# A change to a kernel

A Trainium2 kernel in raw Bass. Each change is traced through the code before it is run; then its result is given, and at the end why.

## The inputs

The reference program's inputs, by name, type and shape:

~~~text
L0_attn_x: float32 [2, 1024, 512]
L0_attn_Wq: float32 [512, 512]
L0_attn_bq: float32 [512]
L0_attn_Wk: float32 [128, 512]
L0_attn_bk: float32 [128]
L0_attn_Wv: float32 [128, 512]
L0_attn_bv: float32 [128]
L0_attn_Wo: float32 [512, 512]
L0_attn_bo: float32 [512]
L0_ffn_gate_w: float32 [1408, 512]
L0_ffn_up_w: float32 [1408, 512]
L0_ffn_down_w: float32 [512, 1408]
L0_ffn_gate_s: float32 [1408]
L0_ffn_up_s: float32 [1408]
L0_ffn_down_s: float32 [512]
~~~

## The kernel

This version passes the check below. Parts that the changes do not touch are left out, as marked.

~~~python
import itertools
from contextlib import ExitStack
import numpy as np
import concourse.bass as bass
import concourse.mybir as mybir
F32 = mybir.dt.float32
F32R = mybir.dt.float32r
BF16 = mybir.dt.bfloat16
ALU = mybir.AluOpType
ACT = mybir.ActivationFunctionType
AX = mybir.AxisListType
B, T, D = 2, 1024, 512
# ... lines 13 to 15 left out
NG = B * NKV
# ... lines 17 to 24 left out
        self.sem, self.v, self.after = sem, 0, {}
    def next(self, key=None, n=1):
        self.v += n
        self.after[key] = self.v
        return self.sem, n
# ... lines 30 to 47 left out
def post_ln_layer(nc, xT_d, x_d, wqk_d, wv_d, bqk_d, bv_d, wo_d, bo_d, wf_d, gs_d, us_d, ds_d,
# ... lines 49 to 54 left out
    with ExitStack() as ctx:
# ... lines 56 to 72 left out
        nmx = sb("nmx", [128, 2, 32])
# ... lines 74 to 135 left out
        PSA = ctx.enter_context(nc.psum_tensor("PSA", [128, 4, 512], F32))
# ... lines 137 to 178 left out
            + [f"wf{i}" for i in range(FI)] + ["wo2", "wo3"]))
        parts_out = counts_of("parts_out", range(2))
        swapped_in = counts_of("swapped_in", range(2))
        rows_in = counts_of("rows_in", range(3))
        max_in = counts_of("max_in", range(3))
        max_out = counts_of("max_out", range(2))
        num_out = counts_of("num_out", range(2))
        num_in = counts_of("num_in", range(2))
        den_in, rec_out, rec_in = count("den_in"), count("rec_out"), count("rec_in")
        x1_out = counts_of("x1_out", range(1, 4))
        x1_in = counts_of("x1_in", range(1, 4))
        out_out = counts_of("out_out", range(2))
        wr_in = {(i, p): count(f"wr_in{i}_{p}") for i in range(FI) for p in range(2)}
        pe_first, pe_pick = count("pe_first"), count("pe_pick")
        pe_proj, pe_val, pe_max = count("pe_proj"), count("pe_val"), count("pe_max")
        pe_score, pe_pv, pe_out = count("pe_score"), count("pe_pv"), count("pe_out")
        pe_flag, pe_turn, pe_gate, pe_down = count("pe_flag"), count("pe_turn"), count("pe_gate"), count("pe_down")
        act_ev, act_hi, act_pick = count("act_ev"), count("act_hi"), count("act_pick")
        act_split, act_exp, act_pv = count("act_split"), count("act_exp"), count("act_pv")
        act_silu, act_h, act_x, act_parts = count("act_silu"), count("act_h"), count("act_x"), count("act_parts")
        dve_const, dve_rope, dve_lo, dve_pick = count("dve_const"), count("dve_rope"), count("dve_lo"), count("dve_pick")
        dve_val, dve_ms, dve_rec = count("dve_val"), count("dve_ms"), count("dve_rec")
        dve_max = counts_of("dve_max", range(3))
        dve_y, dve_st, dve_x1, dve_flag = count("dve_y"), count("dve_st"), count("dve_x1"), count("dve_flag")
        dve_gate, dve_h, dve_x, dve_z = count("dve_gate"), count("dve_h"), count("dve_x"), count("dve_z")
        dve_out, dve_turn, dve_parts = count("dve_out"), count("dve_turn"), count("dve_parts")
        pool_ms = count("pool_ms")
        pool_one, pool_cs, pool_rope = count("pool_one"), count("pool_cs"), count("pool_rope")
        pool_split, pool_xb, pool_at = count("pool_split"), count("pool_xb"), count("pool_at")
        pool_low, pool_ve, pool_add = count("pool_low"), count("pool_ve"), count("pool_add")
        U = 16 * NG
        SPLIT = U - 12
        HELD = 4 * FI - KEPT
        stream = [(n, qt, g) for n in range(NG) for qh in range(2) for qt in range(4 * qh, 4 * qh + 4)
                  for g in (2, 0, 3, 1)]
        jobs = [(0, 1), (0, 2), (0, 3), (1, 4), (1, 0), (1, 1), (1, 2), (1, 3)]
        project_at = {(1, 10): 2, (4, 10): 3, (5, 2): 4, (6, 2): 5, (8, 2): 6, (8, 10): 7}
        rope_end = {(0, 2): (0, "h0"), (0, 4): (0, "h1"), (0, 5): (0, "out"),
                    (0, 6): (1, "rope"), (0, 10): (1, "h0"), (0, 12): (1, "h1"), (0, 13): (1, "out")}
        for at_u, j in project_at.items():
            u0 = 16 * at_u[0] + at_u[1] + 8
            rope_end.update({divmod(u0, 16): (j, "h0"), divmod(u0 + 2, 16): (j, "h1"), divmod(u0 + 3, 16): (j, "out")})
        values_at = (2, 10)
        out_at = {(10, 2): 0, (10, 10): 1, (11, 2): 2, (11, 10): 3}
        norm_at = {(10, 10): 0, (11, 2): 1, (11, 10): 2}
        recip_at = {(2, 13): 0, (4, 13): 1, (6, 5): 2, (8, 5): 3, (10, 5): 4, (12, 5): 5, (14, 5): 6}
        divide_at = {divmod(16 * n + v + 6, 16): kc for (n, v), kc in recip_at.items()}
        gather_at = {(n, {0: 13}.get(n, 5)): n + 2 for n in range(NG - 2)}
        x_at = {(part // 2, 8 * (part % 2)): (0, part) for part in range(4)}
        x_at.update({(2 + part // 2, 5 + 8 * (part % 2)): (1, part) for part in range(4)})
        ffn_at, low_at = {}, {}
        for i in range(FI):
            ffn_at.setdefault(divmod((181, 184, 189, 192, 204, 205, 207, 209, 221, 223, 228)[i], 16), []).append(i)
            low_at.setdefault(divmod(180 + 8 * (1, 1, 2, 3, 4, 4, 5, 5, 6, 6, 7)[i], 16), []).append(i)
        before_flag = 508
        crosswise = (0, 2, 1, 3)
        def p_index(c):
            return c % NP_ if c < 4 * SPLIT else (c + 4) % (NP_ - 1)
        p_user, p_before = {}, {}
        for c in range(4 * U):
            p_before[c] = p_user.get(p_index(c))
            p_user[p_index(c)] = c
# ... lines 241 to 247 stand in the diff
            return hh >= 1
        def apart(hh):
            return 1 <= hh < 2 * NG - 1
        def low_max(hh):
            return (pool_ms if apart(hh) else dve_ms).at(("low", hh))
        def whole(hh):
            if joined(hh):
                return [dve_ms.at(("join", hh))]
            return [dve_max[slot_of(k)].at(k) for k in last_steps(hh)]
        def slot_pair(s):
            return PSA[:, 2 * s:2 * s + 2, :] if s < 2 else PS2[:, 0:2, :]
        score_bank = {}
        for c in range(4 * SPLIT):
            score_bank[c] = len(score_bank) % 3
        oldest = len(score_bank)
        last_ring = [oldest % 3, (oldest + 1) % 3, (oldest + 2) % 3, 4, 5]
        for i, (u, g) in enumerate(itertools.product(range(SPLIT, U), crosswise)):
            score_bank[4 * u + g] = last_ring[i % 5]
        def score_tile(i):
            return PS2[:, i, :] if i < 3 else PSA[:, i - 4, :]
        def free_banks(u):
            last = score_bank[4 * u + 1]
            return (last + 1) % 3, last
        def ffn_slots(x):
            if x:
                order = [("turn", 0), ("turn", 1), 0, 1, *range(3, FI + 6), ("out", 0), ("out", 1), FI + 6,
                         ("out", 2), ("out", 3), *range(FI + 7, 4 * FI)]
            else:
                order = [("turn", 0), ("turn", 1)]
                for q in range(4 * FI):
                    tb, i = divmod(q, FI)
                    order += [q, *([("out", 2 * q - 6), ("out", 2 * q - 5)] if q in (3, 4) else ())]
                    order += [("turn", 2 * tb + 2 + (i == 6))] if i in (4, 6) and tb < 3 else []
            slots = {what: (513 + j) % 2 for j, what in enumerate(order)}
            if x:
                slots["turn", 1] = slots["turn", 0]
            return slots
        def stays(x):
            return HELD if x else 4 * FI - 2
        def gate_pairs(x, tb, i, j, k):
            if x:
                return [(wr[i][j][:, 128 * k:128 * k + 128], t[:, k, :]) for t in x1Tx[tb % 2]]
            return [(wf[:, i, j, 128 * k:128 * k + 128], x1Tf[tb % 2][:, k, :])]
        def gate_bank(x, q, j):
            if x and q == 2:
                return PS2[:, score_bank[4 * U - 3 + j], :]
            return PSA[:, 2 * ffn_slots(x)[q] + j, :]
        def fill_series():
            return {u: 2 for u in range(U - 8, U)}
        def steps_done(u):
            return min(2 * LEAD + 16 + 2 * (u + 1), len(stream))
        def tensor(e):
            w = Once(e)
            bank_free, slot_free = [None] * 6, [None] * 3
            first_half_free = [None] * 3
            def clear(point):
                if point:
                    w.wait_ge(*point)
            def product(ps, b, m, h, k, first, last, done=None):
                if b == 0 and m in (0, 4):
                    w.wait_ge(*landed[f"wq{m}"].at())
                    w.wait_ge(*landed[f"xT{h}{k}"].at())
# ... lines 310 to 335 left out
            def project_half(j, h, i, ks):
                b, m = jobs[j]
                clear(bank_free[i])
# ... lines 339 to 341 left out
                if ks[-1] == KT - 1:
                    bank_free[i] = act_ev.at((b, m, h))
            def value_rows(b, t, i, ks=range(KT)):
# ... lines 345 to 351 left out
                clear(bank_free[i])
# ... lines 353 to 355 left out
                if t % 4 == 3 and k == KT - 1:
                    op.then_inc(*pe_val.next((b, h)))
                    bank_free[i] = dve_val.at((b, h))
            def maxima_half(j):
                if j >= 2 * len(stream):
                    return
                k, h = divmod(j, 2)
                n, qt, g = stream[k]
                s = slot_of(k)
                clear(first_half_free[s] if h == 0 and first_half_free[s] else slot_free[s])
# ... lines 366 to 376 left out
                if h == 1:
                    op.then_inc(*pe_max.next(k))
                    slot_free[s] = dve_max[s].at(k)
                    first_half_free[s] = dve_max[s].at((k, 0)) if by_halves(k) else None
            def scores(u, g):
                n, v = divmod(u, 16)
                qh, kt = divmod(v, 8)
                c = 4 * u + g
                i = score_bank[c]
                clear(bank_free[i])
                w.wait_ge(*max_in[n % 3].at(2 * n + qh))
                if n == 0:
                    for point in first_rows[qh]:
                        w.wait_ge(*point)
                else:
                    w.wait_ge(*rows_in[n % 3].at(n))
                rows = slice(64 * (g // 2), 64 * (g // 2) + NC_ + 2)
                e.matmul(score_tile(i), Kt[n % 3][rows, 128 * kt:128 * kt + 128],
                         Qt[n % 3][rows, g % 2, 512 * qh:512 * qh + 512], start=True, stop=True).then_inc(*pe_score.next(c))
                bank_free[i] = act_exp.at(c)
            def weigh(u, half=None):
                n, v = divmod(u, 16)
                kt = v % 8
                b, kv = divmod(n, NKV)
                if kt == 0:
                    w.wait_ge(*dve_val.at((b, 1)))
                    if u == 0:
                        clear(bank_free[3])
                    else:
                        w.wait_ge(*act_pv.at(u // 8 - 1))
                o = vo + ((b * 8 + kt) * NKV + kv) * 17
                cols = slice(0, 512) if half is None else slice(256 * half, 256 * half + 256)
                for g in range(4):
                    c = 4 * u + g
                    w.wait_ge(*act_exp.at(c))
                    op = e.matmul(PV[32 * g:32 * g + 32, cols], Bn[:, o:o + 32], Pb[p_index(c)][:, cols],
                                  start=(kt == 0), stop=(kt == 7 and half != 0), tile_position=(0, 32 * g))
                if half != 0:
                    op.then_inc(*pe_pv.next(u))
# ... lines 416 to 440 left out
            def flag_sum():
                s = before_flag % 2
                clear(slot_free[s])
                w.wait_ge(*dve_flag.at("max"))
                w.wait_ge(*dve_const.at())
                e.matmul(slot_pair(s)[0:1, 0, 0:1], lowb[:, :], ones[:, :], start=True, stop=True).then_inc(*pe_flag.next())
                slot_free[s], first_half_free[s] = dve_flag.at("flag"), None
            def turn_rows(x, tb, pair):
                s = ffn_slots(x)["turn", 2 * tb + pair]
                ps = slot_pair(s)
                b, t2 = tb // 2, 2 * (tb % 2) + pair
                clear(slot_free[s])
                w.wait_ge(*dve_x1.at((x and b == 1, b, t2)))
                w.wait_ge(*landed["id"].at())
                for j in range(2):
                    for k in range(KT):
                        op = e.transpose(ps[:, j, 128 * k:128 * k + 128], x1[b][:, 2 * t2 + j, 128 * k:128 * k + 128],
                                         ident[:, :])
                op.then_inc(*pe_turn.next((x, tb, pair)))
                slot_free[s] = (dve_x if x else act_x).at(("turn", tb, pair))
            def gate_products(x, q, first, last):
                tb, i = divmod(q, FI)
                if first == 0 and not (x and q == 2):
                    clear(slot_free[ffn_slots(x)[q]])
                if first == 0:
                    if x and tb:
                        w.wait_ge(*dve_x.at(("x", tb, 1)))
                        w.wait_ge(*dve_x.at(("x", tb, 3)))
                    else:
                        for pair in range(2):
                            w.wait_ge(*(dve_x if x else act_x).at(("turn", tb, pair)))
                    if x:
                        w.wait_ge(*wr_in[i, 0].at())
                steps = [(j, k, m) for j in range(2) for k in range(KT) for m in range(2 if x else 1)]
                for j, k, m in steps[first:last]:
                    if x and q == 2 and (k, m) == (0, 0):
                        w.wait_ge(*act_exp.at(4 * U - 3 + j))
                    v, t = gate_pairs(x, tb, i, j, k)[m]
                    op = e.matmul(gate_bank(x, q, j), v, t, start=(k == 0 and m == 0),
                                  stop=(k == KT - 1 and m == (1 if x else 0)))
                if last >= len(steps):
                    op.then_inc(*pe_gate.next((x, q)))
                    if not (x and q == 2):
                        slot_free[ffn_slots(x)[q]] = dve_gate.at((x, q))
            def down_tile(x, q, t, done):
                i = q % FI
                w.wait_ge(*(dve_h if x else dve_gate).at((x, q)))
                if x:
                    w.wait_ge(*wr_in[i, 1].at())
                    pairs = [(v[:, 128 * t:128 * t + 128], wr[i][2][:, :]) for v in h_parts(q)]
                else:
                    pairs = [(hTf[q % 3][:, 128 * t:128 * t + 128], wf[:, i, 2, :])]
                for m, (v, t_) in enumerate(pairs):
                    end = m == len(pairs) - 1
                    op = e.matmul(bank(t), v, t_, start=(i == 0 and m == 0), stop=(i == FI - 1 and end))
                if done:
                    op.then_inc(*done)
            def down(x, q):
                tb, i = divmod(q, FI)
                if q == 0:
                    w.wait_ge(*act_exp.at(4 * U - 1))
                    w.wait_ge(*act_pv.at(2 * NG - 1))
                    if x:
                        w.wait_ge(*dve_gate.at((x, 2)))
                for t in range(4):
                    if i == 0 and tb > 0:
                        w.wait_ge(*dve_z.at((x, "scale", tb - 1, t)))
                    down_tile(x, q, t, pe_down.next((x, q)) if t == 3 else None)
            def feed_forward(x):
                series = fill_series() if x else {}
                done = 0
                bank_free[4], bank_free[5] = first_half_free[0], slot_free[0]
                for u in range(SPLIT, U):
                    for g in crosswise:
                        scores(u, g)
                    if x and u in (SPLIT, SPLIT + 2):
                        turn_rows(x, 0, (u - SPLIT) // 2)
                    for _ in range(series.get(u, 0)):
                        gate_products(x, 0, done, done + 1)
                        done += 1
                    weigh(u - 1)
                slot_free[0], first_half_free[0] = bank_free[5], None
                if x:
                    gate_products(x, 1, 0, 4)
                weigh(U - 1)
                if x:
                    gate_products(x, 1, 4, 16)
                    gate_products(x, 2, 0, 16)
                    gate_products(x, 3, 0, 16)
                    down(x, 0)
                else:
                    for pair in range(2):
                        turn_rows(x, 0, pair)
                for q in range(2 if x else 0, 4 * FI):
                    tb, i = divmod(q, FI)
                    if not x or q >= 4:
                        gate_products(x, q, 0, 16 if x else 8)
                    first_out = FI + 5 if x else 3
                    if q in (first_out, first_out + 1):
                        for t2 in (2 * (q - first_out), 2 * (q - first_out) + 1):
                            s = ffn_slots(x)["out", t2]
                            out_project(x, 1, t2, [PSA[:, 2 * s + j, :] for j in range(2)], [slot_free[s], None])
                            slot_free[s] = dve_y.at((x, 1, 2 * t2 + 1))
                    if not x and i in (4, 6) and tb < 3:
                        turn_rows(x, tb + 1, (4, 6).index(i))
                    if 1 <= q <= stays(x):
                        down(x, q - 1)
                rows = range(stays(x), 4 * FI)
                order = [(t, q) for t in range(2) for q in rows[:-1]] + [(t, 4 * FI - 1) for t in range(2)]
                for t, q in order + [(t, q) for t in (2, 3) for q in rows]:
                    down_tile(x, q, t, pe_down.next((x, "last", t)) if q == 4 * FI - 1 else None)
            w.wait_ge(*pool_one.at("first"))
            for _ in range(2):
                e.matmul(PV[:, :], Vflat[:, 0:128], Vflat[:, 0:512], start=True, stop=True)
            fill(0, 0, 0, 1, 2, 3)
            fill(1, 0, 0, 1, 2, 3)
            fill(0, 1, 0, 1, 2, 3)
            fill(1, 1, 0)
            pick(0, 0, 0, PSA[:, 0, :], dve_lo.at((0, 0)))
            fill(1, 1, 1, 2, 3)
            value_rows(0, 0, 3, (0, 1))
            for a in range(2):
                pick(1, 0, 2 + 2 * a, bank(2 * a), dve_lo.at((1, 0)))
            pick(0, 1, 0, PSA[:, 1, :], dve_lo.at((0, 1)))
            first_rows = [[act_pick.at(("k", 1)), dve_pick.at(("k", 1)), act_pick.at(("q", 0, 0)), dve_pick.at(("q", 0, 1))],
                          [act_pick.at(("q", 1, 0)), act_pick.at(("q", 1, 1))]]
            value_rows(0, 0, 3, (2, 3))
            value_rows(0, 1, 3)
            w.wait_ge(*act_pick.at(("k", 1)))
            w.wait_ge(*dve_pick.at(("k", 1)))
            w.wait_ge(*act_ev.at(("first", 1, 1)))
            bank_free[2] = dve_pick.at(("q", 0, 1))
            halves = itertools.count()
            def advance(times):
                for _ in range(times):
                    maxima_half(next(halves))
            def pick_last(a):
                clear(bank_free[3])
                pick(1, 1, 2 + 2 * a, bank(3), pool_cs.at("lo"))
                bank_free[3] = act_pick.at(("q", 1, a))
            for k in range(8 + LEAD):
                advance(4)
                if k == 0:
                    value_rows(0, 2, 3)
                    value_rows(0, 3, 3)
                elif k < 3:
                    project_half(0, 0, 2, (2 * k - 2, 2 * k - 1))
                elif k == 3:
                    value_rows(0, 4, 2)
                    pick_last(0)
                elif k == 4:
                    value_rows(0, 5, 2)
                    value_rows(0, 6, 2)
                elif k == 5:
                    value_rows(0, 7, 2)
                    pick_last(1)
                else:
                    j, h = ((0, 1), (1, 0), (1, 1))[(k - 6) // 2]
                    project_half(j, h, (2, 3)[h], (2 * (k % 2), 2 * (k % 2) + 1))
            bank_free[0] = bank_free[1] = dve_max[2].at(20)
            def background(u):
                at_u, pair = divmod(u, 16), free_banks(u)
                if at_u in project_at:
                    for h, i in enumerate(pair):
                        project_half(project_at[at_u], h, i, (0, 1, 2, 3))
                if at_u == values_at:
                    for t in range(8):
                        value_rows(1, t, pair[t // 4])
                if at_u in out_at:
                    t2 = out_at[at_u]
                    out_project(False, 0, t2, [bank(i) for i in pair], [bank_free[i] for i in pair])
                    for j, i in enumerate(pair):
# ... lines 613 to 638 stand in the diff
                if at_u == (15, 2):
                    w.wait_ge(*dve_flag.at("flag"))
            v0 = [c.v for c in counts]
            start = dict(w.passed), list(bank_free), list(slot_free)
            low_bits = e.value_load(flag[0:1, 0:1])
            with e.If(low_bits < 1):
                feed_forward(True)
            for c, v in zip(counts, v0):
                c.v = v
            w.passed, bank_free[:], slot_free[:] = start
            with e.Else():
                feed_forward(False)
        def scalar(e):
            w = Once(e)
            def load(dst, src, name):
                e.dma_start(dst, src).then_inc(*landed[name].next(n=16))
            def evacuate_last():
                raw, qrot, _, _ = cols_of(1, 1)
                w.wait_ge(*pe_first.at((1, 1)))
                w.wait_ge(*landed["bqk"].at())
                e.activation(raw, PSA[:, 3, :], ACT.Identity, bias=bqk[:, 0:1]).then_inc(*act_ev.next(("first", 1, 1)))
            def swap_last():
                raw, qrot, _, _ = cols_of(1, 1)
                w.wait_ge(*act_ev.at(("first", 1, 1)))
                for p in (0, 64):
                    e.copy(qrot[64 - p:128 - p, :], raw[p:p + 64, :]).then_inc(*act_ev.next("swapped"))
            def round_first(i, h, point):
                w.wait_ge(*point)
                e.copy(hi_r[i][:, 512 * h:512 * h + 512], cols_of(i, h)[0]).then_inc(*act_hi.next(("first", i, h)))
            def place(dst, src, point, key):
                w.wait_ge(*point)
                e.copy(dst, src).then_inc(*act_pick.next(key))
            def round_w(m):
                w.wait_ge(*landed[f"wq{m}"].at())
                e.copy(wh0[m][:, :, :], wqk[:, m]).then_inc(*act_split.next(("w0", m)))
            def round_x(*js):
                for j in js:
                    h, k = divmod(j, KT)
                    w.wait_ge(*landed[f"xT{h}{k}"].at())
                    e.copy(xh0[j][:, :], xT[:, h, k, :]).then_inc(*act_split.next(("x0", h, k)))
            def evacuate_raw(j, h, i):
                b, m = jobs[j]
                w.wait_ge(*pe_proj.at((b, m, h)))
                w.wait_ge(*landed["bqk"].at())
                if j < 2:
                    w.wait_ge(*parts_out[j].at((0, (4, 0)[j])))
                    w.wait_ge(*pe_pick.at(((0, 1, 0), (1, 1, 4))[j]))
                else:
                    w.wait_ge(*parts_out[j % 2].at(jobs[j - 2]))
                e.activation(qraw[j % 2][:, 512 * h:512 * h + 512], bank(i), ACT.Identity, bias=bqk[:, m:m + 1]).then_inc(
                    *act_ev.next((b, m, h)))
            def round_half(j, h):
                c = slice(512 * h, 512 * h + 512)
                w.wait_ge(*pool_rope.at((j, "rope")))
                e.copy(qrots[j % 2][:, c].bitcast(F32R), qraw[j % 2][:, c]).then_inc(*act_hi.next((j, h)))
            def exponent(u, g):
                c = 4 * u + g
                w.wait_ge(*pe_score.at(c))
                if p_before[c] is not None:
                    w.wait_ge(*pe_pv.at(p_before[c] // 4))
                e.activation(Pb[p_index(c)], score_tile(score_bank[c]), ACT.Exp, scale=0.25).then_inc(*act_exp.next(c))
            def finish(u):
# ... lines 701 to 826 left out
                if at_u in rope_end and rope_end[at_u][1] in ("h0", "h1"):
                    round_half(rope_end[at_u][0], int(rope_end[at_u][1] == "h1"))
                if at_u == (15, 2):
                    w.wait_ge(*dve_flag.at("flag"))
            v0, passed = [c.v for c in counts], dict(w.passed)
            low_bits = e.value_load(flag[0:1, 0:1])
            with e.If(low_bits < 1):
                feed_forward(True)
            for c, v in zip(counts, v0):
                c.v = v
            w.passed = passed
            with e.Else():
                feed_forward(False)
        def vector(e):
            w = Once(e)
            before_ln = []
            def turn_pairs(i, h):
                raw, qrot, cos, sin = cols_of(i, h)
                ps, m = PSA[:, 2 * i + h, :], (4, 0)[i]
                w.wait_ge(*pe_first.at((i, h)))
                w.wait_ge(*landed["bqk"].at())
                w.wait_ge(*landed[f"sin{h}"].at())
                w.wait_ge(*landed[f"cos{h}"].at())
                for p in (0, 64):
                    e.scalar_tensor_tensor(out=qrot[64 - p:128 - p, :], in0=ps[p:p + 64, :], scalar=bqk[p:p + 64, m:m + 1],
                                           in1=sin[p:p + 64, :], op0=ALU.add, op1=ALU.mult).then_inc(
                        *dve_rope.next(("swap", i, h)))
                e.scalar_tensor_tensor(out=raw, in0=ps, scalar=bqk[:, m:m + 1], in1=cos, op0=ALU.add, op1=ALU.mult).then_inc(
                    *dve_rope.next(("cos", i, h)))
                w.wait_ge(*dve_rope.at(("cos", i, h)))
                e.tensor_tensor(raw, raw, qrot, ALU.subtract).then_inc(*dve_rope.next((i, h)))
            def low_first(i, h):
                c = slice(512 * h, 512 * h + 512)
                w.wait_ge(*act_hi.at(("first", i, h)))
                e.tensor_tensor(lo_r[i][:, c], cols_of(i, h)[0], hi_r[i][:, c].bitcast(F32), ALU.subtract).then_inc(
                    *dve_lo.next((i, h)))
            def place(dst, src, point, key):
                w.wait_ge(*point)
                e.tensor_copy(dst, src).then_inc(*dve_pick.next(key))
            def add_values(b, h, i):
                w.wait_ge(*pe_val.at((b, h)))
                w.wait_ge(*landed["bv"].at())
                w.wait_ge(*pool_one.at())
                e.tensor_tensor(
                    Vp[:, b, 4 * h:4 * h + 4, :, 0:HD], bank(i).rearrange("p (t v c) -> p t v c", t=4, v=NKV),
                    bv[:, :].rearrange("p (o v c) -> p o v c", o=1, v=NKV).to_broadcast([128, 4, NKV, HD]),
                    ALU.add).then_inc(*dve_val.next((b, h)))
            def maximum(k, halves=(0, 1)):
                if k >= len(stream):
                    return
                s, hh = slot_of(k), k // 16
                g, qt = stream[k][2], stream[k][1]
                c0 = 4 * g + qt % 4
                if hh >= 2:
                    w.wait_ge(*low_max(hh - 2))
                if by_halves(k):
                    for h in halves:
                        w.wait_ge(*pe_max.at((k, 0) if h == 0 else k))
                        col = nmx[:, hh % 2, c0 + 16 * (h == 0):c0 + 16 * (h == 0) + 1]
                        e.tensor_reduce(col, slot_pair(s)[:, h, :], AX.X, ALU.max, negate=True).then_inc(
                            *dve_max[s].next((k, 0) if h == 0 else k))
                else:
# ... lines 889 to 901 stand in the diff
                    w.wait_ge(*dve_max[slot_of(k)].at(k))
                top, rest = (nmx[:, hh % 2, c:c + 16].rearrange("p (g t) -> p g t", t=4)[:, :, (2 if hh == 1 else 0):4]
                             for c in (0, 16))
                e.tensor_tensor(top, top, rest, ALU.min).then_inc(*dve_ms.next(("join", hh)))
            def split_max(hh):
                top = nmx[:, hh % 2, 0:16]
                for point in whole(hh):
                    w.wait_ge(*point)
                if hh >= 1:
                    w.wait_ge(*dve_ms.at(("turn", hh - 1)))
                e.tensor_copy(msp[:, 0:16], top).then_inc(*dve_ms.next(("high", hh)))
                w.wait_ge(*dve_ms.at(("high", hh)))
                e.tensor_tensor(msp[:, 16:32], top, msp[:, 0:16].bitcast(F32), ALU.subtract).then_inc(
                    *dve_ms.next(("low", hh)))
            def turn_max(hh):
                w.wait_ge(*low_max(hh))
                if hh >= 2:
                    w.wait_ge(*max_out[hh % 2].at(hh - 2))
                e.transpose(mrow[:, hh % 2, :], msp[:, :].bitcast(F32)).then_inc(*dve_ms.next(("turn", hh)))
            def reciprocal(kc):
                w.wait_ge(*den_in.at(kc))
                if kc >= 1:
                    w.wait_ge(*rec_out.at(kc - 1))
                e.reciprocal(rn[:, :], dn[:, :]).then_inc(*dve_rec.next(kc))
            def measure_rows(src, points, key):
                for point in points + before_ln:
                    w.wait_ge(*point)
                for j, row in enumerate(src):
                    e.bn_stats(st[:, j, :], row).then_inc(*dve_st.next(("stats", key)))
                w.wait_ge(*dve_st.at(("stats", key)))
                for j in range(len(src)):
                    e.bn_aggr(mv[:, j, :], st[:, j, :]).then_inc(*dve_st.next(("aggr", key)))
            def scale_rows(rows, key, done, done_key):
                w.wait_ge(*pool_ve.at(("pow", key)))
                for j, row in enumerate(rows):
                    e.tensor_scalar(row, row, mv[:, j, 0:1], ve[:, 1, j:j + 1], ALU.subtract, ALU.mult).then_inc(
                        *done.next(done_key))
                before_ln[:] = [done.at(done_key)]
            def rows_of(b, t2):
                return [x1[b][:, 2 * t2 + j, :] for j in range(2)]
            def first_norm(x, b, t2):
                key = (x and b == 1, b, t2)
                measure_rows(rows_of(b, t2), [dve_y.at((x and b == 1, b, 2 * t2 + 1))], key)
                scale_rows(rows_of(b, t2), key, dve_x1, key)
            def add_rows(x, b, t2, banks):
                for j, row in enumerate(rows_of(b, t2)):
                    w.wait_ge(*pe_out.at((x, b, 2 * t2 + j)))
                    w.wait_ge(*pool_xb.at((b, 7)))
                    e.tensor_tensor(row, row, banks[j], ALU.add).then_inc(*dve_y.next((x, b, 2 * t2 + j)))
            def turn_rows(tb, pair):
                s = ffn_slots(True)["turn", 2 * tb + pair]
                w.wait_ge(*pe_score.at(64 * (NG - 1) - 1))
                for j in range(2):
                    c0 = 256 * pair + 128 * j
                    src = PSA[:, 2 * s + j, :].rearrange("p (k c) -> p k c", k=KT)
                    hi, lo = (t[:, :, c0:c0 + 128] for t in x1Tx[tb % 2])
                    w.wait_ge(*pe_turn.at((True, tb, pair)))
                    e.tensor_copy(hi, src).then_inc(*dve_x.next(("copy", tb, pair, j)))
                    w.wait_ge(*dve_x.at(("copy", tb, pair, j)))
                    e.tensor_tensor(lo, src, hi.bitcast(F32), ALU.subtract).then_inc(*dve_x.next(("turn", tb, pair)))
            def turn_blocks(b, t2, y, *points):
                w.wait_ge(*dve_x1.at((b == 1, b, t2)))
# ... lines 964 to 1051 left out
                        turn_rows(0, (u - SPLIT) // 2)
                    if u == U - 9:
                        first_norm(x, 0, 3)
                    if x and u in (U - 8, U - 7):
                        turn_blocks(0, u - U + 10, pair_of(wo, u - U + 8), landed["wo2"].at())
                if x:
                    gate(x, 0)
                    gate(x, 1)
                    low_h(0)
                    low_h(1)
                    reciprocal(7)
                    gate(x, 2)
                else:
                    reciprocal(7)
                for q in range(2 if x else 0, 4 * FI):
                    tb, i = divmod(q, FI)
                    if not x or q >= 3:
                        gate(x, q)
                    if x:
                        low_h(q)
                    if tb >= 1 and i == 1:
                        add_x1(x, tb - 1)
                    if tb >= 1 and i == 2:
                        scale_rows([zz(x, t) for t in range(4)], (x, "z", tb - 1), dve_out, (x, tb - 1))
                    if x and q in (8, 9, 19, 20, 30, 31):
                        first = 2 * (q in (9, 20, 31))
                        low_x1(1 + (q >= 19) + (q >= 30), first, first + 1)
                    if x and q in (8, 9):
                        low_rows(q - 8)
                    if x and q == 10:
                        low_rows(2)
                        low_rows(3)
                    if x and 12 <= q < 12 + KT:
                        low_out(q - 12)
                    if x and q == 17:
                        for j in range(2):
                            turn_blocks(1, j, yt[j], pe_gate.at((x, FI - 1)))
                    if x and q == 18:
                        for j in range(2):
                            turn_blocks(1, 2 + j, pair_of(wo, j), pe_out.at((x, 1, 7)))
                    first_out = FI + 5 if x else 3
                    if q in (first_out, first_out + 1):
                        for t2 in (2 * (q - first_out), 2 * (q - first_out) + 1):
                            s = ffn_slots(x)["out", t2]
                            add_rows(x, 1, t2, [PSA[:, 2 * s + j, :] for j in range(2)])
                            first_norm(x, 1, t2)
                    if i == 0 and tb >= 1:
                        scale_down(x, tb - 1)
                w.wait_ge(*landed["ds"].at())
                for point in before_ln:
                    w.wait_ge(*point)
                last_scale(x, 0)
                last_scale(x, 1)
                last_measure(x, 0)
                last_scale(x, 2)
                last_measure(x, 1)
                last_rows(x, 0)
                last_measure(x, 2)
                last_scale(x, 3)
                last_measure(x, 3)
                for t in range(1, 4):
                    last_rows(x, t)
            for i in range(3):
# ... lines 1115 to 1120 stand in the diff
            low_first(0, 0)
            turn_pairs(0, 1)
            low_first(1, 0)
            low_first(0, 1)
            place(Qt[0][:, 1, 0:512], bank(2), pe_pick.at((1, 0, 4)), ("q", 0, 1))
            place(Kt[0][64:64 + NC_, 512:1024], PSA[64:64 + NC_, 1, :], pe_pick.at((0, 1, 0)), ("k", 1))
            steps = itertools.count()
            for k in range(8 + LEAD):
                maximum(next(steps))
                maximum(next(steps))
                if k in (1, 6):
                    add_values(0, k // 6, 3 - k // 6)
            for u in range(SPLIT):
                at_u = divmod(u, 16)
                maximum(next(steps))
                k = next(steps)
                if at_u in norm_at:
                    first_norm(False, 0, norm_at[at_u])
                if at_u == values_at:
                    for h, i in enumerate(free_banks(u)):
                        add_values(1, h, i)
                if at_u in out_at:
                    add_rows(False, 0, out_at[at_u], [bank(i) for i in free_banks(u)])
                maximum(k)
                if at_u in recip_at:
                    reciprocal(recip_at[at_u])
                if at_u == (15, 0):
                    w.wait_ge(*pool_low.at((FI - 1, 2)))
                    e.tensor_reduce(lowb[:, :], lowsum, AX.X, ALU.max).then_inc(*dve_flag.next("max"))
                if at_u == (15, 1):
                    w.wait_ge(*pe_flag.at())
                    e.tensor_scalar(flag[0:1, 0:1], slot_pair(before_flag % 2)[0:1, 0, 0:1], 0.0, None,
                                    ALU.is_gt).then_inc(*dve_flag.next("flag"))
                if at_u == (15, 2):
                    w.wait_ge(*dve_flag.at("flag"))
            v0, passed, ln0 = [c.v for c in counts], dict(w.passed), list(before_ln)
            low_bits = e.value_load(flag[0:1, 0:1])
            with e.If(low_bits < 1):
                feed_forward(True)
            for c, v in zip(counts, v0):
                c.v = v
            w.passed, before_ln[:] = passed, ln0
            with e.Else():
                feed_forward(False)
        def gpsimd(e):
            w = Once(e)
            def low_w(m):
                w.wait_ge(*act_split.at(("w0", m)))
                e.tensor_tensor(wl0[m][:, :, :], wqk[:, m], wh0[m][:, :, :].bitcast(F32), ALU.subtract).then_inc(
                    *pool_split.next(("w0", m)))
            def low_x(*js):
                for j in js:
                    h, k = divmod(j, KT)
                    w.wait_ge(*act_split.at(("x0", h, k)))
                    e.tensor_tensor(xl0[j][:, :], xT[:, h, k, :], xh0[j][:, :].bitcast(F32), ALU.subtract).then_inc(
                        *pool_split.next(("x0", h, k)))
            def split_max(hh):
                top = nmx[:, hh % 2, 0:16]
                for point in whole(hh):
                    w.wait_ge(*point)
                w.wait_ge(*dve_ms.at(("turn", hh - 1)))
                e.tensor_copy(msp[:, 0:16], top).then_inc(*pool_ms.next(("high", hh)))
                w.wait_ge(*pool_ms.at(("high", hh)))
                e.tensor_tensor(msp[:, 16:32], top, msp[:, 0:16].bitcast(F32), ALU.subtract).then_inc(
                    *pool_ms.next(("low", hh)))
# ... lines 1186 to 1253 left out
            def spread_of(n, key):
                w.wait_ge(*dve_st.at(("aggr", key)))
                w.wait_ge(*dve_const.at())
# ... lines 1257 to 1312 left out
            for u in range(SPLIT):
# ... lines 1314 to 1316 left out
                if u % 8 == 3 and apart(steps_done(u) // 16 - 1):
                    split_max(steps_done(u) // 16 - 1)
# ... lines 1319 to 1662 left out
~~~

## The check

Each version is built for the chip and then run in the instruction-level simulator with its race detector on. The run must end, and the outputs must be finite and agree with the reference within bounds. A version can fail by a data race, a semaphore race, a deadlock, NaN or inf, wrong values, a read of memory that it has not written, or a refusal by the build. The simulator fills memory that was never written with NaN and refuses most reads of bytes that still belong to an earlier tile.

## Change 1, to the kernel above

~~~diff
--- before.py
+++ after.py
@@ -241,7 +241,7 @@
         def slot_of(k):
             return k % 3 if k <= 20 else (k + (k >= before_flag)) % 2
         def by_halves(k):
-            return k >= 24
+            return k >= 24 and stream[k][2] != 1
         def last_steps(hh):
             return sorted({slot_of(k): k for k in range(16 * hh, 16 * hh + 16)}.values())
         def joined(hh):
@@ -613,26 +613,16 @@
                         bank_free[i] = dve_y.at((False, 0, 2 * t2 + j))
             for u in range(SPLIT):
                 at_u = divmod(u, 16)
-                if u % 2 == 0:
-                    scores(u, 0)
-                    advance(3)
-                    scores(u, 1)
-                    background(u)
-                    scores(u, 2)
-                    if u >= 1:
+                for g in range(4):
+                    scores(u, g)
+                    advance(1)
+                    if g == 1:
+                        background(u)
+                    if u % 2 and u >= 2 and g == 0:
+                        weigh(u - 2, 1)
+                    if u % 2 == 0 and u >= 1 and g == 2:
                         weigh(u - 1, 0)
-                    advance(1)
-                    scores(u, 3)
-                else:
-                    scores(u, 0)
-                    advance(1)
-                    if u >= 2:
-                        weigh(u - 2, 1)
-                    scores(u, 1)
-                    advance(2)
-                    scores(u, 2)
-                    advance(1)
-                    scores(u, 3)
+                if u % 2:
                     weigh(u - 1)
                 if at_u == (15, 1):
                     flag_sum()
@@ -889,13 +879,14 @@
                     w.wait_ge(*pe_max.at(k))
                     e.tensor_reduce(nmx[:, hh % 2, c0:c0 + 1], slot_pair(s), AX.XY, ALU.max, negate=True).then_inc(
                         *dve_max[s].next(k))
-                if 1 in halves and k % 16 == 15:
+                if 1 in halves and k % 16 == 15 and not apart(hh):
                     if joined(hh):
                         join_max(hh)
-                    if not apart(hh):
-                        split_max(hh)
-                        turn_max(hh)
-                if k % 16 == 0 and k > 16 and apart(hh - 1):
+                    split_max(hh)
+                    turn_max(hh)
+                if k % 16 == 0 and hh >= 1 and apart(hh - 1):
+                    join_max(hh - 1)
+                if 1 in halves and k % 16 == 1 and hh >= 1 and apart(hh - 1):
                     turn_max(hh - 1)
             def join_max(hh):
                 for k in last_steps(hh):
@@ -1115,6 +1106,7 @@
                 for p in (32, 96):
                     e.memset(Kt[i][p:p + 18, :].bitcast(F32), 1.0).then_inc(*dve_const.next())
             e.memset(ones[:, :], 1.0).then_inc(*dve_const.next())
+            e.memset(nmx[:, :, 16:32], 3.0e38).then_inc(*dve_const.next())
             e.memset(half[:, :], -0.5).then_inc(*dve_const.next())
             turn_pairs(0, 0)
             turn_pairs(1, 0)
~~~

### Trace

1. The hunks in order.
- `by_halves`: now false where `stream[k][2] == 1`. This touches `nmx` columns, the keys of `pe_max` and `dve_max`, and `first_half_free`.
- Tensor loop: `scores`, `advance`, `background` and `weigh` are reordered. This touches `bank_free`, `slot_free`, `PV` and the waits on `max_in`.
- `maximum` tail: for `apart(hh)`, `join_max` moves to step `16(hh+1)` and `turn_max` to step `16(hh+1)+1`. This touches `nmx`, `msp`, `dve_ms` and `pool_ms`.
- A new `memset` of `nmx[:, :, 16:32]` on VectorE, counted on `dve_const`.

2. Constants. `U = 16 * NG`, and `at_u == (15, 2)` must lie below `SPLIT = U - 12`, so NG is at least 16; with NG = 16, U = 256, SPLIT = 244 and `len(stream)` = 512. `LEAD` is left out. The prologue tests `k == 5` and indexes a three-entry table with `(k - 6) // 2`, so `8 + LEAD` is at most 12. The table holds three projections of two k each, which gives LEAD = 4. Check: 48 + 4·244 = 1024 halves = 2·512, which agrees. VectorE does steps 0..23 in the prologue, then k = 24+2u and 25+2u in trip u. `steps_done(u)` = 26+2u.

3. Which steps change mode. The g order is (2, 0, 3, 1), so g = 1 means k % 4 == 3. From k = 24 on, steps 27, 31, 35, ... now reduce the whole `slot_pair(s)` into column `c0 = 4 + qt % 4`, columns 4..7. Columns 20..23 are no longer written by a reduce. `AX.XY` over a two-bank PSUM pair into SBUF is one PSUM input on VectorE, which is legal.

4. Who writes columns 20..23 before `join_max` reads `rest`? The new memset writes 3.0e38, which is finite in float32, for both parities. `min(top, 3.0e38)` returns `top`, the negated whole maximum. `join_max` writes only `top`, so the columns keep the constant. For hh = 1 the slice `2:4` reads columns 22 and 23 among others, also set. No unwritten read arises and the values are right.

5. Is the memset ordered before that read? The Trainium skill, "VectorE: DVE Perf Modes", warns that a same-engine read after write needs a semaphore. `join_max` itself waits only on `dve_max`. The chain is this: the memset increments `dve_const`, the later `turn_pairs(0, 0)` ops increment `dve_rope` on the same engine, and the engine waits `dve_rope.at(("cos", i, h))` before going on. The Trainium skill, "PSUM — Partial Sum Buffer", states that the VectorE queue is strict FIFO, and the first page names one intervening op as removing the stale read. Dozens of self-waited ops lie between the memset and the first write to column 16+ at k = 24. The `dve_const` total rises by one, and the waits take `dve_const.at()` symbolically.

6. Slots on TensorE. For k > 20 and below 508, s = k % 2. Step 27 (s = 1, whole): at h == 1 it sets `slot_free[1] = dve_max[1].at(27)` and `first_half_free[1] = None`. Step 29 at h = 0 then clears `slot_free[1]`, so both banks wait for the whole reduce. Step 27 itself at h = 0 clears `dve_max[1].at((25, 0))` and at h = 1 clears `at(25)`. Both keys exist, as 25 is by halves. The increment of key `(k, 0)` on `pe_max` is in lines left out.

7. The end of the stream. `slot_of(507)` = 1, the flag takes slot 0, and 508..511 map to 1, 0, 1, 0. Step 511 is now whole in slot 0, so `first_half_free[0]` is None and `bank_free[4]` is None in `feed_forward`. Can a score overwrite `PSA[:, 0]` before reduce 511? `oldest` = 976, so `last_ring` = [1, 2, 0, 4, 5]. Bank 4 is first used at i = 3, which is u = 244, g = 3. At u = 244: n = 15, qh = 0, and the wait is `max_in[0].at(30)`, covering steps up to 495 only. `weigh(243)` comes after these scores. No `bank_free[4]` wait remains.

8. Testing step 7 further. In `scores(244, 3)`, `clear(None)` does nothing. The earlier waits of TensorE in this trip are `bank_free[1]`, `[2]` and `[0]`, all `act_exp` points. `flag_sum` ran at u = 241. The wait `dve_flag.at("flag")` at u = 242 comes after VectorE step 24+482+1 = 507 and the flag op, so it covers nothing later. The halves of steps 510 and 511 are issued in u = 243. Step 510 waits `dve_max[1]` for 508, and step 511 waits `dve_max[0]` for `(509, 0)` and 509. Nothing on TensorE waits for `dve_max[0].at(511)` until `bank_free[5]`, at i = 4 (u = 245, g = 0), after the bank-4 score.

9. Another route in the `x` branch? `turn_rows(x, 0, 0)` at u == SPLIT comes after all four `scores`, and uses slot (513+0) % 2 = 1. It is too late. Does `act_exp` imply reduce 511? `exponent` waits `pe_score` and `pe_pv` only. Part of the ScalarE loop is left out. The latest exps that TensorE waits on before this score are c = 973, 974 and 975, the last users of banks 1, 2 and 0; `weigh(242)` waits on those of u = 242. The score for 975 is issued before the last `advance(1)`, which is half 1 of step 511. A ScalarE wait on reduce 511 before exp 975 is not visible in the printed lines.

10. The conflict. VectorE's `tensor_reduce(..., slot_pair(0), AX.XY)` for k = 511 reads `PSA[:, 0:2, :]` after `pe_max.at(511)`. TensorE's `e.matmul(score_tile(4), ...)` writes `PSA[:, 0, :]` four matmuls after that increment. In the passing code `first_half_free[0] = dve_max[0].at((511, 0))` ordered them, and with 511 % 4 == 3 that point is now None. A write and a read of one PSUM bank have no order between them, in either branch of the `If`.

11. The moved join and turn. For hh = 1, GpSimd's `split_max` runs at u = 3 (`steps_done` = 32) and waits `("join", 1)`, now issued at k = 32. That needs `pe_max` 32, halves 64 and 65, in TensorE trip u = 4. `scores` needs `max_in.at(1)` first at u = 8, so TensorE is not blocked. `turn_max(1)` at k = 33 needs halves 66 and 67, also in u = 4. `max_in.at(2)` is needed at u = 16, and turn 2 comes at k = 49 in u = 12. No cycle forms on the printed lines. At k = 16, `apart(0)` is false.

12. Reuse of `nmx` parity. Step 32 writes parity 0 after `low_max(0)`, then `join_max(1)` touches parity 1. Step 48 waits `low_max(1)`, which follows join 1. For hh = 31, join, split and turn follow step 511, and `split_max` waits turn 30 from k = 497. These are ordered.

13. `background(u)` now also runs on odd u. Every key in `project_at`, `values_at` and `out_at` has an even v, so nothing new fires. The `weigh` order per u is unchanged.

14. Weighing. Values, initialisation and wait cycles close. The one fault is the lost wait on bank 4 at u = 244: the score matmul into `PSA[:, 0, :]` is unordered against the whole reduce of step 511. The missing order holds on every schedule, so the race detector should report it before any output is compared. The forecast is a data race in PSUM.

Verdict before the run: it fails with a data race (chance of passing: 7 in 100).

### Result

The version failed with a data race.

~~~text
PsumBankConflict: PSUM bank conflict (core 0): PE WRITE(PSA) and the earlier DVE READ(PSA) both use PSUM bank 0, partitions 0-31, and nothing orders them: the earlier instruction is DVE instruction #1006 and engine PE is only synchronized with DVE instructions through #1003.
Prior Instruction I-14266 : DVE TensorReduce wait:S[pe_max]>=878 out=[dt.float32@nmx_set+39:[[64, 128], [1, 1]]] in=[dt.float32@PSA_set:[[2048, 128], [512, 2], [1, 512]]] op=AluOpType.max axis=AxisListType.XY negate=True  update:S[dve_max0]++1
Current Instruction I-6828 :  PE Matmult out=[dt.float32@PSA_set:[[2048, 128], [1, 512]]] in=[dt.float32r@Qt0_105_set+132096:[[2048, 50], [1, 512]], dt.float32r@Kt0_106_set+66048:[[1024, 50], [1, 128]]] start_tensor_calc=True stop_tensor_calc=True tile_size=(64, 128) tile_position=(64, 0)  update:S[pe_score]++1
~~~

## Trying a fix

Steps 7 and 10 found it: `nmx` offset 39 is parity 1, column 7, so step 511. PE, synchronized through DVE #1003, writes bank 0 without reduce #1006. The `by_halves` line empties `first_half_free[0]`; `bank_free[4]` must fall back to `slot_free[0]`, as `maxima_half` does.

~~~diff
--- before.py
+++ after.py
@@ -510,5 +510,5 @@
                 series = fill_series() if x else {}
                 done = 0
-                bank_free[4], bank_free[5] = first_half_free[0], slot_free[0]
+                bank_free[4], bank_free[5] = first_half_free[0] or slot_free[0], slot_free[0]
                 for u in range(SPLIT, U):
                     for g in crosswise:
~~~

The score at u = 244, g = 3 now waits for `dve_max[0].at(511)` in both branches. Reduce 511 needs only `pe_max.at(511)`, which TensorE issues in trip 243, so no cycle forms on the printed lines and no count changes. What remains is a second fault hidden behind this one, likely in the moved `join_max` and `turn_max` or in left-out GpSimd and DMA waits. The traced order of those closes. Chance of passing: 85 in 100.

The patched version passed the check.

The run passed, so the fallback cures the fault under the check; it was not run on a chip. It adds no more order than needed, since the single reduce of step 511 reads both banks, and it keeps every hunk of the change. The fallback also covers the `Else` branch, where `first_half_free[0]` is already None. No run tested the moved `join_max` and `turn_max` or the `memset` alone, so none of them is proven separately.

## Why change 1 failed

The Trainium skill, "PSUM — Partial Sum Buffer", gives the rule: accesses of two engines to one bank and quadrant must be ordered by a semaphore. Before the change, in the `If` branch, `dve_max[0].at((511, 0))` in `bank_free[4]` did that. A chip would be harmed too whenever the two overlap (not run): that page gives `PSUM_COLLISION` and wrong data for the reader, here the row maxima.

The trace in hindsight. The forecast before the first run was right: steps 7 and 10 named the very pair that the message reports.

Step 10 says the write comes "four matmuls after that increment". It is the eighth: `weigh(242)` issues four matmuls, then three scores precede it. Step 10 also says that `first_half_free[0]` ordered the pair in the passing code. That holds for the `If` branch only: `feed_forward(True)` sets it to None, and `start` does not restore `first_half_free` before the `Else` branch is built. On the printed lines the `Else` branch of the passing kernel therefore had no wait for this pair either.

Step 5 counts "Dozens of self-waited ops" before step 24. Dozens of ops stand there, but only a few are followed by a wait of VectorE on its own count: one in each `turn_pairs`, and those in `split_max(0)` and `turn_max(0)`. The order that the step claims still holds.

Step 7 calls `max_in[0].at(30)` a wait "covering steps up to 495 only". With `turn_max(30)` moved behind step 497, it follows that reduce as well, which is still short of step 511.

Step 2 inferred NG = 16 and LEAD = 4 without the left-out lines; the offsets and the count 878 agree with both. That count also settles step 6: key `(k, 0)` is incremented only for steps by halves. Step 9 rested on a left-out part of the ScalarE loop; the message shows no order through it. The patched version keeps the hunks of steps 4, 5 and 11 to 13.

To carry over. When a change alters which steps leave a free-point such as `first_half_free` as None, follow every reader of that variable with the value left by the last step. A hand-over to another phase can turn into a skipped wait on a PSUM bank.
